# A change to a kernel

A Trainium2 kernel in Tile. Each change is traced through the code before it is run; then its result is given, and at the end why.

## The inputs

From the reference program:

~~~python
kernel_name = 'mk_conv_preact_d2_conv_nchw32_f4a4f8'
def setup_inputs(seed: int = 0):
    np.random.seed(seed)
    _w = jnp.asarray
    def _rec_inputs():
        import jax
        import jax.numpy as jnp
        _gk = jax.random.key(seed)
        x = 0.007807 + 0.1251 * jax.random.normal(jax.random.fold_in(_gk, 1), (32, 32, 128, 128), jnp.float32)
        return x
    x = _rec_inputs()
    def _L0_conv_setup():
        import jax, jax.numpy as jnp
        import numpy as np
        NUM_ITER = 5
        B_S, C, N_C = (32, 32, 128)
        key = jax.random.key(seed)
        X = jax.random.normal(key, (B_S, C, N_C, N_C), dtype=jnp.float32)
        A = jnp.einsum('bcij,bckj->bcik', X, X) / N_C
        A = A + 0.001 * jnp.eye(N_C, dtype=jnp.float32)
        return {'A': A}
    _L0_conv_all = _L0_conv_setup()
    _L0_conv_in = {k: v for k, v in _L0_conv_all.items() if k in ()}
    del _L0_conv_all
    def _L1_conv_setup():
        import jax, jax.numpy as jnp
        import numpy as np
        M1 = 32
        M2 = 32
        key = jax.random.key(seed)
        k1, k2, k3 = jax.random.split(key, 3)
        in_ch, out_ch = (32, 32)
        scale = 1.0 / (in_ch * out_ch)
        x = jax.random.normal(k1, (8, in_ch, 256, 256), dtype=jnp.float32)
        weights1 = scale * jax.random.uniform(k2, (in_ch, out_ch, M1, M2), dtype=jnp.float32)
        weights2 = scale * jax.random.uniform(k3, (in_ch, out_ch, M1, M2), dtype=jnp.float32)
        return {'x': x, 'weights1': weights1, 'weights2': weights2}
    _L1_conv_all = _L1_conv_setup()
    _L1_conv_in = {k: v for k, v in _L1_conv_all.items() if k in ('weights1', 'weights2', )}
    del _L1_conv_all
    return {
        "x": x,
        "L1_conv_weights1": _L1_conv_in["weights1"],
        "L1_conv_weights2": _L1_conv_in["weights2"],
    }
~~~

## The kernel

This version passes the check below. Lines that stand in the diff are not repeated here, as marked.

~~~python
from contextlib import ExitStack
import concourse.bass as bass
import concourse.tile as tile
from concourse import mybir
from concourse.masks import make_identity
from concourse._compat import with_exitstack
F32 = mybir.dt.float32
AF = mybir.ActivationFunctionType
ALU = mybir.AluOpType
AX = mybir.AxisListType
PSUM = bass.MemoryType.PSUM
DRAM = bass.MemoryType.DRAM
P = 128
B = 32
# ... lines 15 to 362 stand in the diff
    n = np.arange(P)
# ... lines 364 to 390 stand in the diff
~~~

## The check

Each version is built for the chip and then run in the instruction-level simulator with its race detector on. The run must end, and the outputs must be finite and agree with the reference within bounds. A version can fail by a data race, a semaphore race, a deadlock, NaN or inf, wrong values, a read of memory that it has not written, or a refusal by the build. The simulator fills memory that was never written with NaN and refuses most reads of bytes that still belong to an earlier tile. Tile gives a tile its slot at its first write; tiles of one tag take their slots in the order in which the code first writes them, while other ready work may be reordered; a deadlock over slots is found when the kernel is built.

## Change 1, to the kernel above

~~~diff
--- before.py
+++ after.py
@@ -15,348 +15,468 @@
 C = 32
 G = 16
 LANES = 4
-NSTEPS = 5
+GROUPS = (26, 6)
+QA = 3 + 12 ** (1 / 3)
+QR = 2 * QA - 9
+QD = 39 / QA
 EPS = 1e-5
-KIN = 16
+K = 64
+KK = 16
 L = 32
-T_FH = slice(0, 128)
-T_FW = slice(128, 192)
-T_IW = slice(192, 448)
-T_IH = slice(448, 576)
+T_FW = slice(0, 64)
+T_FH = slice(64, 192)
+T_IH = slice(192, 448)
+T_IW = slice(448, 576)
 T_COLS = 576
 @with_exitstack
 def conv_preact_kernel(
     ctx: ExitStack,
     tc: tile.TileContext,
     x: bass.AP,
-    w1: bass.AP,
-    w2: bass.AP,
+    xt_in: bass.AP,
+    wk: bass.AP,
     table: bass.AP,
     out: bass.AP,
 ):
     nc = tc.nc
     const = ctx.enter_context(tc.tile_pool(name="const", bufs=1))
     dram = ctx.enter_context(tc.tile_pool(name="dram", bufs=1, space=DRAM))
-    spec = ctx.enter_context(tc.tile_pool(name="spec", bufs=1))
     tab = const.tile([P, T_COLS], F32, name="tab")
     nc.sync.dma_start(out=tab, in_=table)
     ident = const.tile([P, P], F32, name="ident")
     make_identity(nc, ident)
-    eye15 = const.tile([P, 4, P], F32, name="eye15")
-    for j in range(4):
-        nc.vector.tensor_scalar_mul(eye15[:, j, :], ident, 1.5)
+    eyes = {}
+    for name, f in (("eye15", 1.5), ("eye_d", QD), ("eye_q", 36 / 16)):
+        eyes[name] = const.tile([P, 4, P], F32, name=name)
+        for j in range(4):
+            nc.vector.tensor_scalar_mul(eyes[name][:, j, :], ident, f)
     avg_mean = const.tile([P, P], F32, name="avg_mean")
     nc.vector.memset(avg_mean, -1.0 / 512)
     avg_q = const.tile([P, P], F32, name="avg_q")
     nc.vector.memset(avg_q, 1.0 / (P * P))
+    avg_v = const.tile([P, 1], F32, name="avg_v")
+    nc.vector.memset(avg_v, 0.5 / (P * P))
+    avg_0 = const.tile([P, 1], F32, name="avg_0")
+    nc.vector.memset(avg_0, -P * P / 512)
     mid = [dram.tile([P, C, P], F32, name=f"mid{b}", tag=f"mid{b}") for b in range(B)]
-    xs = spec.tile([P, KIN, L, B], F32, name="xs")
-    with ExitStack() as phase:
-        xp = phase.enter_context(tc.tile_pool(name="xp", bufs=3))
-        up = phase.enter_context(tc.tile_pool(name="up", bufs=1))
-        nsp = phase.enter_context(tc.tile_pool(name="nsp", bufs=8))
-        small = phase.enter_context(tc.tile_pool(name="small", bufs=2))
-        ps_ns = phase.enter_context(tc.tile_pool(name="ps_ns", bufs=5, space=PSUM))
-        ps_ax = phase.enter_context(tc.tile_pool(name="ps_ax", bufs=2, space=PSUM))
-        ps_st = phase.enter_context(tc.tile_pool(name="ps_st", bufs=1, space=PSUM))
-        def root(v, n, tag, f=1.0):
-            s0 = small.tile([P, n], F32, tag=f"{tag}_s0", name=f"{tag}_s0")
-            nc.scalar.activation(s0, v, AF.Sqrt, scale=1.0 / (f * f))
-            q = small.tile([P, n], F32, tag=f"{tag}_q", name=f"{tag}_q")
-            nc.vector.reciprocal(q, s0)
-            nc.vector.tensor_mul(q, q, v)
-            nc.vector.scalar_tensor_tensor(q, q, 1.0 / (f * f), s0, ALU.mult, ALU.add)
-            s = small.tile([P, n], F32, tag=f"{tag}_s", name=f"{tag}_s")
-            nc.vector.tensor_scalar_mul(s, q, 0.5 * f)
-            return s
-        def stats(st, tag):
-            f = st.rearrange("p (g c) (e t) -> p g (c e) t", c=2, t=3)
-            ms = small.tile([P, G], F32, tag=f"{tag}_ms", name=f"{tag}_ms")
-            nc.vector.tensor_reduce(ms, f[:, :, :, 1], AX.X, ALU.add)
-            pm = ps_st.tile([P, 64], F32, tag="st", name=f"{tag}_pm")
-            nc.tensor.matmul(pm[:, 0:G], avg_mean, ms, start=True, stop=True)
-            nm = small.tile([P, G], F32, tag=f"{tag}_nm", name=f"{tag}_nm")
-            nc.vector.tensor_copy(nm, pm[:, 0:G])
-            d = small.tile([P, G, 4], F32, tag=f"{tag}_d", name=f"{tag}_d")
-            nc.vector.tensor_tensor(
-                d, f[:, :, :, 1], nm[:, :, None].to_broadcast([P, G, 4]), ALU.add
-            )
-            nc.vector.tensor_mul(d, d, d)
-            nc.vector.scalar_tensor_tensor(
-                d, d, 64.0, f[:, :, :, 2], ALU.mult, ALU.add
-            )
-            q = small.tile([P, C], F32, tag=f"{tag}_qs", name=f"{tag}_qs")
-            nc.vector.tensor_reduce(
-                q, d.rearrange("p g (c e) -> p (g c) e", e=2), AX.X, ALU.add
-            )
-            pq = ps_st.tile([P, 64], F32, tag="st", name=f"{tag}_pq")
-            nc.tensor.matmul(pq[:, 0:C], avg_q, q, start=True, stop=True)
-            return nm, pq[:, 0:C]
-        def prep(b, made):
-            xt = xp.tile([P, C, P], F32, tag="xt", name=f"xt{b}")
-            for i in range(4):
-                nc.sync.dma_start(
-                    out=xt[:, 8 * i : 8 * i + 8, :],
-                    in_=x[b, 8 * i : 8 * i + 8].rearrange("c h w -> h c w"),
-                )
-            yield
-            st = small.tile([P, C, 6], F32, tag="a_st", name=f"a_st{b}")
-            for c in range(C):
-                nc.vector.bn_stats(st[:, c, :], xt[:, c, :])
-                if c % 8 == 7:
+    xs = [dram.tile([KK, P, n, 32], F32, name=f"xs{i}", tag=f"xs{i}") for i, n in enumerate(GROUPS)]
+    od = [
+        dram.tile([n, 2, K, 16, L], F32, name=f"od{i}", tag=f"od{i}") for i, n in enumerate(GROUPS)
+    ]
+    where = [(i, b) for i, n in enumerate(GROUPS) for b in range(n)]
+    sets = ctx.enter_context(tc.tile_pool(name="sets", bufs=1))
+    stp = ctx.enter_context(tc.tile_pool(name="stp", bufs=2))
+    up = ctx.enter_context(tc.tile_pool(name="up", bufs=1))
+    sp = ctx.enter_context(tc.tile_pool(name="sp", bufs=2))
+    small = ctx.enter_context(tc.tile_pool(name="small", bufs=2))
+    modes = ctx.enter_context(tc.tile_pool(name="modes", bufs=1))
+    inv = ctx.enter_context(tc.tile_pool(name="inv", bufs=1))
+    ps_ns = ctx.enter_context(tc.tile_pool(name="ps_ns", bufs=5, space=PSUM))
+    ps_ax = ctx.enter_context(tc.tile_pool(name="ps_ax", bufs=3, space=PSUM))
+    wts = [modes.tile([P, 4, 4, 4, C], F32, name=f"wt{i}") for i in range(2)]
+    xks = [modes.tile([P, B, 32], F32, name=f"xk{i}") for i in range(2)]
+    for t in wts + xks:
+        nc.gpsimd.memset(t, 0.0)
+    def bank(pool=None):
+        if pool is None:
+            pool = ps_ax
+        return pool.tile([P, 4, P], F32, tag="ps", name="ps")
+    def root(v, n, tag, f=1.0):
+        s0 = small.tile([P, n], F32, tag=f"{tag}_s0", name=f"{tag}_s0")
+        nc.scalar.activation(s0, v, AF.Sqrt, scale=1.0 / (f * f))
+        q = small.tile([P, n], F32, tag=f"{tag}_q", name=f"{tag}_q")
+        nc.vector.reciprocal(q, s0)
+        nc.vector.tensor_mul(q, q, v)
+        nc.vector.scalar_tensor_tensor(q, q, 1.0 / (f * f), s0, ALU.mult, ALU.add)
+        s = small.tile([P, n], F32, tag=f"{tag}_s", name=f"{tag}_s")
+        nc.vector.tensor_scalar_mul(s, q, 0.5 * f)
+        return s
+    def moments(st, tag):
+        f = st.rearrange("p (g c) (e t) -> p g (c e) t", c=2, t=3)
+        ms = small.tile([P, G], F32, tag=f"{tag}_ms", name=f"{tag}_ms")
+        nc.vector.tensor_reduce(ms, f[:, :, :, 1], AX.X, ALU.add)
+        pm = bank()[:, 0, 0:G]
+        nc.tensor.matmul(pm, avg_mean, ms, start=True, stop=True)
+        nm = small.tile([P, G], F32, tag=f"{tag}_nm", name=f"{tag}_nm")
+        nc.vector.tensor_copy(nm, pm)
+        d = small.tile([P, G, 4], F32, tag=f"{tag}_d", name=f"{tag}_d")
+        nc.vector.tensor_tensor(
+            d, f[:, :, :, 1], nm[:, :, None].to_broadcast([P, G, 4]), ALU.add
+        )
+        nc.vector.tensor_mul(d, d, d)
+        nc.vector.scalar_tensor_tensor(d, d, 64.0, f[:, :, :, 2], ALU.mult, ALU.add)
+        return ms, nm, d
+    def prep(b, made):
+        st = small.tile([P, C, 6], F32, tag="a_st", name=f"a_st{b}")
+        tiles = []
+        def load(i):
+            t = stp.tile([P, 8, P], F32, tag="xs", name=f"xs{b}_{i}")
+            nc.sync.dma_start(out=t, in_=xt_in[b, :, 8 * i : 8 * i + 8, :])
+            tiles.append(t)
+        load(0)
+        yield
+        for i in range(4):
+            if i < 3:
+                load(i + 1)
+            for c in range(8):
+                nc.vector.bn_stats(st[:, 8 * i + c, :], tiles[i][:, c, :])
+                if c % 4 == 3:
                     yield
-            nm, pq = stats(st, "a")
-            yield
-            v = small.tile([P, C + G], F32, tag="a_v", name=f"a_v{b}")
-            nc.vector.tensor_copy(v[:, 0:C], pq)
-            vg = small.tile([P, G], F32, tag="a_vg", name=f"a_vg{b}")
-            nc.vector.tensor_reduce(
-                vg, v[:, 0:C].rearrange("p (g c) -> p g c", c=2), AX.X, ALU.add
-            )
-            nc.vector.tensor_scalar(v[:, C:], vg, 0.5, EPS, ALU.mult, ALU.add)
-            s = root(v, C + G, "a_r")
-            inv = small.tile([P, C + G], F32, tag="a_inv", name=f"a_inv{b}")
-            nc.vector.reciprocal(inv, s)
-            yield
-            sc = small.tile([P, C], F32, tag="a_sc", name=f"a_sc{b}")
-            nc.vector.tensor_scalar_mul(sc, inv[:, 0:C], 1.0 / P)
-            n = small.tile([P, G, 2], F32, tag="a_n", name=f"a_n{b}")
-            nc.vector.tensor_tensor(
-                n,
-                s[:, 0:C].rearrange("p (g c) -> p g c", c=2),
-                inv[:, C:, None].to_broadcast([P, G, 2]),
+        _, nm, d = moments(st, "a")
+        q = small.tile([P, C], F32, tag="a_qs", name=f"a_qs{b}")
+        nc.vector.tensor_reduce(
+            q, d.rearrange("p g (c e) -> p (g c) e", e=2), AX.X, ALU.add
+        )
+        pq = bank()[:, 0, 0:C]
+        nc.tensor.matmul(pq, avg_q, q, start=True, stop=True)
+        v = small.tile([P, C + G], F32, tag="a_v", name=f"a_v{b}")
+        nc.vector.tensor_copy(v[:, 0:C], pq)
+        yield
+        vg = small.tile([P, G], F32, tag="a_vg", name=f"a_vg{b}")
+        nc.vector.tensor_reduce(
+            vg, v[:, 0:C].rearrange("p (g c) -> p g c", c=2), AX.X, ALU.add
+        )
+        nc.vector.tensor_scalar(v[:, C:], vg, 0.5, EPS, ALU.mult, ALU.add)
+        s = root(v, C + G, "a_r")
+        inv = small.tile([P, C + G], F32, tag="a_inv", name=f"a_inv{b}")
+        nc.vector.reciprocal(inv, s)
+        yield
+        sc = small.tile([P, C], F32, tag="a_sc", name=f"a_sc{b}")
+        nc.vector.tensor_scalar_mul(sc, inv[:, 0:C], 1.0 / P)
+        n = small.tile([P, G, 2], F32, tag="a_n", name=f"a_n{b}")
+        nc.vector.tensor_tensor(
+            n,
+            s[:, 0:C].rearrange("p (g c) -> p g c", c=2),
+            inv[:, C:, None].to_broadcast([P, G, 2]),
+            ALU.mult,
+        )
+        nn = small.tile([P, C], F32, tag="a_nn", name=f"a_nn{b}")
+        nc.vector.tensor_scalar_mul(nn, n.rearrange("p g c -> p (g c)"), float(P))
+        sn = root(nn, C, "a_t")
+        scr = small.tile([P, C], F32, tag="a_scr", name=f"a_scr{b}")
+        nc.vector.tensor_scalar_mul(scr, sc, QR)
+        off = small.tile([P, G, 2], F32, tag="a_off", name=f"a_off{b}")
+        nc.vector.tensor_tensor(
+            off,
+            scr.rearrange("p (g c) -> p g c", c=2),
+            nm[:, :, None].to_broadcast([P, G, 2]),
+            ALU.mult,
+        )
+        made[b] = (nm, sc, sn, scr, off.rearrange("p g c -> p (g c)"))
+        yield
+    def four(tag, bufs):
+        return sets.tile([P, 4, P], F32, tag=tag, name=tag, bufs=bufs)
+    def taken(ps, tag, bufs=4, f=1.0):
+        t = four(tag, bufs)
+        if f == 1.0:
+            nc.scalar.copy(t, ps)
+        else:
+            nc.scalar.mul(t, ps, f)
+        return t
+    def plus(ps, f, t, tag, bufs=4):
+        s = four(tag, bufs)
+        nc.vector.scalar_tensor_tensor(s, ps, f, t, ALU.mult, ALU.add)
+        return s
+    def products(lhsT, rhs):
+        ps = bank(ps_ns)
+        for j in range(4):
+            nc.tensor.matmul(ps[:, j, :], lhsT[:, j, :], rhs[:, j, :], start=True, stop=True)
+        return ps
+    def transposed(t, pool=None):
+        ps = bank(pool)
+        for j in range(4):
+            nc.tensor.transpose(ps[:, j, :], t[:, j, :], ident)
+        return ps
+    raw = {}
+    def fetch(b, g):
+        xt, t = four("xt", 10), four("b", 5)
+        nc.sync.dma_start(out=xt, in_=xt_in[b, :, 4 * g : 4 * g + 4, :])
+        nc.sync.dma_start(out=t, in_=x[b, 4 * g : 4 * g + 4].rearrange("c h w -> h c w"))
+        raw[b, g] = xt, t
+    def staged(b, g, nm, sc, sn, scr, off):
+        chans = range(4 * g, 4 * g + 4)
+        m = four("x", 5)
+        xt, mb = raw.pop((b, g))
+        for j, c in enumerate(chans):
+            nc.gpsimd.tensor_scalar(
+                m[:, j, :],
+                xt[:, j, :],
+                nm[:, c // 2 : c // 2 + 1],
+                sc[:, c : c + 1],
+                ALU.add,
                 ALU.mult,
             )
-            nn = small.tile([P, C], F32, tag="a_nn", name=f"a_nn{b}")
-            nc.vector.tensor_scalar_mul(nn, n.rearrange("p g c -> p (g c)"), float(P))
-            sn = root(nn, C, "a_t")
-            made[b] = (xt, nm, sc, sn)
+            nc.scalar.activation(
+                mb[:, j, :],
+                mb[:, j, :],
+                AF.Identity,
+                bias=off[:, c : c + 1],
+                scale=scr[:, c : c + 1],
+            )
+        r = four("r", 5)
+        nc.gpsimd.tensor_tensor(r, mb, eyes["eye_d"], ALU.add)
+        return xt, m, mb, r
+    def quartic(m, mb, r):
+        v = plus(products(mb, m), -1 / (QA * QR), m, "v")
+        yield
+        w = plus(transposed(v, ps_ns), -QA, r, "w", 3)
+        yield
+        q = plus(products(v, w), -QA / 16, eyes["eye_q"], "q")
+        yield
+        return q
+    def newton(g, sn, xt, m, mb, r):
+        q = yield from quartic(m, mb, r)
+        y = taken(products(q, m), "y")
+        yield
+        m = taken(products(q, y), "m")
+        yield
+        mb = taken(transposed(m, ps_ns), "mb", 2, QR)
+        r = four("r", 5)
+        nc.gpsimd.tensor_tensor(r, mb, eyes["eye_d"], ALU.add)
+        yield
+        q = yield from quartic(m, mb, r)
+        pw, py = products(q, m), products(q, y)
+        w, y = taken(pw, "t", 3), taken(py, "y4", 2)
+        yield
+        t = plus(products(w, q), -0.5, eyes["eye15"], "t", 3)
+        yield
+        ps = products(t, y)
+        for j in range(4):
+            c = 4 * g + j
+            nc.vector.scalar_tensor_tensor(
+                xt[:, j, :], ps[:, j, :], sn[:, c : c + 1], xt[:, j, :], ALU.mult, ALU.add
+            )
+        yield
+    def forward(b, q, u, st, pair):
+        ps = bank()
+        for i, xt in enumerate(pair):
+            nc.tensor.matmul(ps[64 * i : 64 * i + 64], tab[:, T_FW], xt, start=True, stop=True)
+        sw = four("sw", 2)
+        nc.scalar.copy(sw, ps)
+        for i, xt in enumerate(pair):
+            nc.sync.dma_start(out=mid[b][:, 8 * q + 4 * i : 8 * q + 4 * i + 4, :], in_=xt)
+        for j in range(4):
+            nc.vector.bn_stats(st[:, 8 * q + j, :], pair[0][:, j, :])
+        yield
+        ps = transposed(sw)
+        for i in range(2):
+            c = 8 * q + 4 * i
+            nc.scalar.copy(
+                u[:, :, :, c : c + 4].rearrange("h s l c -> h (s l) c"),
+                ps[:, :, 64 * i : 64 * i + 64].rearrange("h c m -> h m c"),
+            )
+        for j in range(4):
+            nc.vector.bn_stats(st[:, 8 * q + 4 + j, :], pair[1][:, j, :])
+        yield
+    def spectrum(b, u, st):
+        uv = u.rearrange("h s (t e l) c -> h s e t (l c)", e=2, l=4)
+        ps = bank()
+        for s in range(2):
+            for e in range(2):
+                nc.tensor.matmul(
+                    ps[64 * e : 64 * e + 64],
+                    tab[:, T_FH.start + s * K : T_FH.start + (s + 1) * K],
+                    uv[:, s, e],
+                    start=(s == 0),
+                    stop=(s == 1),
+                )
+        z = four("z", 1)
+        nc.scalar.copy(z, ps)
+        yield
+        ms, _, d = moments(st, "b")
+        yield
+        q = small.tile([P, G], F32, tag="b_qs", name=f"b_qs{b}")
+        nc.vector.tensor_reduce(q, d, AX.X, ALU.add)
+        qr = small.tile([P, 4, G, 2], F32, tag="b_qr", name=f"b_qr{b}")
+        nc.vector.tensor_copy(qr, q[:, None, :, None].to_broadcast([P, 4, G, 2]))
+        mr = small.tile([P, G, 2], F32, tag="b_mr", name=f"b_mr{b}")
+        nc.vector.tensor_copy(mr, ms[:, :, None].to_broadcast([P, G, 2]))
+        pv = bank()[:, 0, :]
+        nc.tensor.matmul(
+            pv[:, 0:1], qr.rearrange("p l g c -> p (l g c)"), avg_v, start=True, stop=True
+        )
+        nc.tensor.matmul(
+            pv[0:C, 1:2], mr.rearrange("p g c -> p (g c)"), avg_0, start=True, stop=True
+        )
+        v = small.tile([P, 2], F32, tag="b_v", name=f"b_v{b}")
+        nc.vector.tensor_scalar(v[:, 0:1], pv[:, 0:1], 1.0, EPS, ALU.mult, ALU.add)
+        nc.vector.tensor_copy(v[0:C, 1:2], pv[0:C, 1:2])
+        yield
+        s = root(v[:, 0:1], 1, "b_r", 256.0)
+        r = small.tile([P, 1], F32, tag="b_inv", name=f"b_inv{b}")
+        nc.vector.reciprocal(r, s)
+        yield
+        ps = transposed(z)
+        spec = sp.tile([P, KK, 4, 8], F32, tag="spec", name=f"spec{b}")
+        nc.scalar.activation(
+            spec.rearrange("p k q t -> p t q k"),
+            ps.rearrange("p t (e q k) -> p (t e) q k", e=2, q=4),
+            AF.Identity,
+            scale=r,
+        )
+        nc.vector.scalar_tensor_tensor(
+            spec[0:C, 0, 0, 0:1], v[0:C, 1:2], r[0:C], spec[0:C, 0, 0, 0:1], ALU.mult, ALU.add
+        )
+        yield
+        i, j = where[b]
+        nc.sync.dma_start(
+            out=xs[i][:, :, j, :].rearrange("k p m -> p k m"),
+            in_=spec.rearrange("p k q t -> p k (q t)"),
+        )
+        yield
+    def mode_products(i):
+        n = GROUPS[i]
+        def load(step):
+            kk, h = divmod(step, 2)
+            wt = wts[step % 2]
+            for l4 in range(4):
+                rows = slice(32 * l4, 32 * l4 + 32)
+                nc.sync.dma_start(out=wt[rows, l4], in_=wk[kk, h, rows])
+            if not h:
+                nc.sync.dma_start(out=xks[kk % 2][:, 0:n, :], in_=xs[i][kk])
+        load(0)
+        for step in range(2 * KK):
             yield
-        def bank(pool, tag):
-            return pool.tile([P, 4, P], F32, tag=tag, name=tag)
-        def three_less(ps, tag, bufs):
-            t = nsp.tile([P, 4, P], F32, tag=tag, name=tag, bufs=bufs)
-            nc.vector.scalar_tensor_tensor(t, ps, -0.5, eye15, ALU.mult, ALU.add)
-            return t
-        def taken(ps, tag, bufs):
-            t = nsp.tile([P, 4, P], F32, tag=tag, name=tag, bufs=bufs)
-            nc.scalar.copy(t, ps)
-            return t
-        def products(lhsT, rhs):
-            ps = bank(ps_ns, "ns")
+            kk, h = divmod(step, 2)
+            wt, xk = wts[step % 2], xks[kk % 2]
+            if step + 1 < 2 * KK:
+                load(step + 1)
+            if not h:
+                om = modes.tile([P, C, L], F32, tag="om", name=f"om{i}_{kk}", bufs=2)
+            pm = bank()
+            for t in range(4):
+                for q in range(4):
+                    nc.tensor.matmul(
+                        pm[32 * q : 32 * q + 32, t, :],
+                        xk[:, :, 8 * q + 4 * h + t],
+                        wt[:, :, q, t, :],
+                        start=True,
+                        stop=True,
+                    )
+            src = pm.rearrange("p t (l o) -> p o (t l)", l=4)
+            dst = om[:, :, 16 * h : 16 * h + 16]
+            nc.scalar.copy(dst, src)
+            if h:
+                yield
+                for q in range(4):
+                    nc.sync.dma_start(
+                        out=od[i][:, :, KK * q + kk],
+                        in_=om[32 * q : 32 * q + n].rearrange("b (e o) l -> b e o l", e=2),
+                    )
+        yield
+    def inverse(b):
+        g, n = where[b]
+        ob = inv.tile([P, 16, L], F32, tag="ob", name=f"ob{b}", bufs=2)
+        nc.sync.dma_start(out=ob, in_=od[g][n].rearrange("e k o l -> (e k) o l"))
+        yield
+        for d in range(2):
+            pg = [bank() for _ in range(2)]
             for j in range(4):
-                nc.tensor.matmul(
-                    ps[:, j, :], lhsT[:, j, :], rhs[:, j, :], start=True, stop=True
-                )
-            return ps
-        def transposed(t):
-            ps = bank(ps_ns, "ns")
-            for j in range(4):
-                nc.tensor.transpose(ps[:, j, :], t[:, j, :], ident)
-            return ps
-        def newton(g, xt, nm, sc, sn):
-            chans = range(4 * g, 4 * g + 4)
-            y = nsp.tile([P, 4, P], F32, tag="y", name="y0")
-            for j, c in enumerate(chans):
-                nc.gpsimd.tensor_scalar(
-                    y[:, j, :],
-                    xt[:, c, :],
-                    nm[:, c // 2 : c // 2 + 1],
-                    sc[:, c : c + 1],
-                    ALU.add,
-                    ALU.mult,
-                )
-            yield
-            zt = three_less(transposed(y), "zt", 8)
-            yield
-            y = taken(products(zt, y), "y", 8)
-            yield
-            for _ in range(NSTEPS - 2):
-                t = three_less(products(zt, y), "t", 5)
-                yield
-                tt = taken(transposed(t), "tt", 5)
-                yield
-                py, pz = products(tt, y), products(t, zt)
-                y, zt = taken(py, "y", 8), taken(pz, "zt", 8)
-                yield
-            tt = three_less(products(y, zt), "tt", 5)
-            yield
-            ps = products(tt, y)
-            for j, c in enumerate(chans):
-                nc.vector.scalar_tensor_tensor(
-                    xt[:, c, :], ps[:, j, :], sn[:, c : c + 1], xt[:, c, :], ALU.mult, ALU.add
-                )
-            yield
-        def post(b, xt):
-            nc.sync.dma_start(out=mid[b], in_=xt)
-            st = small.tile([P, C, 6], F32, tag="b_st", name=f"b_st{b}")
-            for c in range(C):
-                nc.vector.bn_stats(st[:, c, :], xt[:, c, :])
-                if c % 8 == 7:
-                    yield
-            nm, pq = stats(st, "b")
-            yield
-            vg = small.tile([P, G], F32, tag="b_vg", name=f"b_vg{b}")
-            nc.vector.tensor_reduce(
-                vg, pq.rearrange("p (g c) -> p g c", c=2), AX.X, ALU.add
-            )
-            v = small.tile([P, G], F32, tag="b_v", name=f"b_v{b}")
-            nc.vector.tensor_scalar(v, vg, 0.5, EPS, ALU.mult, ALU.add)
-            s = root(v, G, "b_r", 256.0)
-            r = small.tile([P, G], F32, tag="b_inv", name=f"b_inv{b}")
-            nc.vector.reciprocal(r, s)
-            yield
-            u = up.tile([P, P, C], F32, tag="u", name=f"u{b}")
-            for q in range(C // 4):
-                xn = nsp.tile([P, 4, P], F32, tag="xn", name=f"xn{b}_{q}", bufs=2)
                 for i in range(2):
-                    g = 2 * q + i
-                    nc.gpsimd.tensor_scalar(
-                        xn[:, 2 * i : 2 * i + 2, :],
-                        xt[:, 2 * g : 2 * g + 2, :],
-                        nm[:, g : g + 1],
-                        r[:, g : g + 1],
-                        ALU.add,
-                        ALU.mult,
-                    )
-                yield
-                ps = bank(ps_ax, "ax")
-                for j in range(4):
-                    nc.tensor.matmul(
-                        ps[:, j, :], xn[:, j, :], tab[:, T_FH], start=True, stop=True
-                    )
-                nc.scalar.copy(u[:, :, 4 * q : 4 * q + 4], ps.rearrange("w c m -> w m c"))
-            yield
-            uv = u.rearrange("w (s k r) c -> w s k (r c)", s=2, r=4)
-            ps = ps_ax.tile([P, KIN, L], F32, tag="ax", name=f"f{b}")
-            for kin in range(KIN):
-                for s in range(2):
-                    nc.tensor.matmul(
-                        ps[:, kin, :],
-                        uv[:, s, kin, :],
-                        tab[:, T_FW.start + s * L : T_FW.start + (s + 1) * L],
-                        start=(s == 0),
-                        stop=(s == 1),
-                    )
-                if kin % 4 == 3:
-                    yield
-            nc.vector.tensor_copy(xs[:, :, :, b], ps)
-            yield
-        made = {}
-        back = []
-        for _ in prep(0, made):
-            pass
-        lanes = [None] * LANES
-        left = [C // 4] * B
-        todo = [(b, g) for b in range(B) for g in range(C // 4)]
-        rounds = 0
-        while todo or any(lanes) or back:
-            for i in range(LANES):
-                if lanes[i] is None and todo and rounds >= 3 * i:
-                    b, g = todo.pop(0)
-                    if g == 0:
-                        while b not in made:
-                            if next(back[0], back) is back:
-                                back.pop(0)
-                        if b + 1 < B:
-                            back.append(prep(b + 1, made))
-                    lanes[i] = (b, newton(g, *made[b]))
-                if lanes[i] is not None:
-                    b, steps = lanes[i]
-                    if next(steps, lanes) is lanes:
-                        lanes[i] = None
-                        left[b] -= 1
-                        if not left[b]:
-                            back.append(post(b, made[b][0]))
-            rounds += 1
-            if back and next(back[0], back) is back:
-                back.pop(0)
-    opool = ctx.enter_context(tc.tile_pool(name="opool", bufs=1))
-    ot = opool.tile([P, 8, 4 * KIN, B], F32, name="ot")
-    with ExitStack() as phase:
-        wp = phase.enter_context(tc.tile_pool(name="wp", bufs=2))
-        mp = phase.enter_context(tc.tile_pool(name="mp", bufs=2))
-        ps_m = phase.enter_context(tc.tile_pool(name="ps_m", bufs=1, space=PSUM))
-        ps_t = phase.enter_context(tc.tile_pool(name="ps_t", bufs=3, space=PSUM))
-        for kq in range(4):
-            wt = wp.tile([P, C, 4, L], F32, tag="wt", name=f"wt{kq}")
-            for r in range(4):
-                src = (w1, w2)[r // 2]
-                k0 = (r % 2) * KIN + 4 * kq
-                nc.sync.dma_start(
-                    out=wt[32 * r : 32 * r + 32], in_=src[:, :, k0 : k0 + 4, :]
-                )
-            om = mp.tile([P, 4, 8, 4, L], F32, tag="om", name=f"om{kq}")
-            for lh in range(2):
-                pm = [
-                    ps_m.tile([P, 16, C], F32, tag=f"pm{r}", name=f"pm{kq}_{lh}_{r}")
-                    for r in range(4)
-                ]
-                for k4 in range(4):
-                    for l in range(16):
-                        for r in range(4):
+                    for s in range(2):
+                        for e in range(2):
+                            col = 64 * i + 32 * s
+                            rows = slice(64 * e, 64 * e + 64)
                             nc.tensor.matmul(
-                                pm[r][32 * k4 : 32 * k4 + 32, l, :],
-                                xs[32 * r : 32 * r + 32, 4 * kq + k4, 16 * lh + l, :],
-                                wt[32 * r : 32 * r + 32, :, k4, 16 * lh + l],
+                                pg[e][col : col + 32, j, :],
+                                ob[rows, 8 * d + 4 * i + j, :],
+                                tab[rows, T_IH.start + s * P : T_IH.start + (s + 1) * P],
                                 start=True,
                                 stop=True,
                             )
-                for r in range(4):
-                    src = pm[r].rearrange("p l (o4 og) -> p og o4 l", o4=4)
-                    dst = om[:, r, :, :, 16 * lh : 16 * lh + 16]
-                    if r % 2:
-                        nc.vector.tensor_copy(dst, src)
-                    else:
-                        nc.scalar.copy(dst, src)
-            for r in range(4):
-                omr = om[:, r].rearrange("p og o4 l -> p og (o4 l)")
-                for h in range(2):
-                    pt = ps_t.tile([P, 4, 4, B], F32, tag="pt", name=f"pt{kq}_{r}_{h}")
-                    for i in range(4):
-                        nc.tensor.transpose(pt[:, i].rearrange("p k b -> p (k b)"), omr[:, 4 * h + i, :], ident)
-                    k0 = KIN * r + 4 * kq
-                    dst = ot[:, 4 * h : 4 * h + 4, k0 : k0 + 4, :]
-                    if h:
-                        nc.vector.tensor_copy(dst, pt)
-                    else:
-                        nc.scalar.copy(dst, pt)
-    with ExitStack() as phase:
-        gp = phase.enter_context(tc.tile_pool(name="gp", bufs=8))
-        yp = phase.enter_context(tc.tile_pool(name="yp", bufs=3))
-        ps_g = phase.enter_context(tc.tile_pool(name="ps_g", bufs=1, space=PSUM))
-        ps_y = phase.enter_context(tc.tile_pool(name="ps_y", bufs=4, space=PSUM))
+            gts, yts = [], []
+            for e in range(2):
+                gts.append(inv.tile([P, 4, P], F32, tag="gt", name=f"gt{b}_{d}_{e}", bufs=2))
+                nc.scalar.copy(gts[e], pg[e])
+                for i in range(2):
+                    o = 16 * e + 8 * d + 4 * i
+                    tag, bufs = spare[o // 4 % len(spare)]
+                    y = (sets if tag == "xt" else inv).tile(
+                        [P, 4, P], F32, tag=tag, name=f"yt{b}_{o}", bufs=bufs
+                    )
+                    nc.sync.dma_start(out=y, in_=mid[b][:, o : o + 4, :])
+                    yts.append((o, y))
+            yield
+            for e in range(2):
+                py = [bank() for _ in range(2)]
+                for i in range(2):
+                    rows = slice(64 * i, 64 * i + 64)
+                    nc.tensor.matmul(
+                        py[i], tab[rows, T_IW], gts[e][rows], start=True, stop=True
+                    )
+                for i in range(2):
+                    y = yts[2 * e + i][1]
+                    nc.vector.tensor_add(y, py[i], y)
+                yield
+                for o, y in yts[2 * e : 2 * e + 2]:
+                    nc.sync.dma_start(out=out[b, :, o : o + 4, :], in_=y)
+    made = {}
+    preps = []
+    posts = []
+    specs = []
+    backs = []
+    def step(queue):
+        if queue and next(queue[0], queue) is queue:
+            queue.pop(0)
+    spare = [("yt", 7)]
+    lanes = [None] * LANES
+    todo = [(b, g) for b in range(B) for g in range(C // 4)]
+    fetches = list(todo)
+    stages = list(todo)
+    ready = []
+    ended = {}
+    def stage():
+        b, g = stages.pop(0)
+        if g == 0:
+            while b not in made:
+                step(preps)
+            if b + 1 < B:
+                preps.append(prep(b + 1, made))
+        ready.append(staged(b, g, *made[b]))
+        if fetches:
+            fetch(*fetches.pop(0))
+    def end(b, g, xt):
+        if g == 0:
+            u = up.tile([P, 2, L, C], F32, tag="u", name=f"u{b}")
+            st = small.tile([P, C, 6], F32, tag="b_st", name=f"b_st{b}")
+            ended[b] = (u, st, [])
+        u, st, done = ended[b]
+        done.append(xt)
+        if g % 2:
+            posts.append(forward(b, g // 2, u, st, done[-2:]))
+        if g == C // 4 - 1:
+            specs.append(spectrum(b, u, st))
+            i, n = where[b]
+            if n == GROUPS[i] - 1:
+                specs.append(follow(i))
+    def follow(i):
+        backs.append(mode_products(i))
         for b in range(B):
-            xt = yp.tile([P, C, P], F32, tag="xt", name=f"yt{b}")
-            nc.sync.dma_start(out=xt, in_=mid[b])
-            for h in range(2):
-                pg = [
-                    ps_g.tile([P, 4, P], F32, tag=f"pg{q}", name=f"pg{b}_{h}_{q}")
-                    for q in range(4)
-                ]
-                for i in range(4):
-                    for s in range(2):
-                        for o4 in range(4):
-                            rows = slice(32 * o4, 32 * o4 + 32)
-                            nc.tensor.matmul(
-                                pg[o4][64 * s : 64 * s + 64, i, :],
-                                ot[rows, 4 * h + i, :, b],
-                                tab[rows, T_IW.start + s * P : T_IW.start + (s + 1) * P],
-                                start=True,
-                                stop=True,
-                            )
-                for o4 in range(4):
-                    gt = gp.tile([P, 4, P], F32, tag="gt", name=f"gt{b}_{h}_{o4}")
-                    nc.scalar.copy(gt, pg[o4])
-                    py = ps_y.tile([P, 4, P], F32, tag="py", name=f"py{b}_{h}_{o4}")
-                    nc.tensor.matmul(py, tab[:, T_IH], gt, start=True, stop=True)
-                    o = 8 * o4 + 4 * h
-                    nc.vector.tensor_add(xt[:, o : o + 4, :], py, xt[:, o : o + 4, :])
-            for i in range(2):
-                nc.scalar.dma_start(
-                    out=out[b, 16 * i : 16 * i + 16].rearrange("c h w -> h c w"),
-                    in_=xt[:, 16 * i : 16 * i + 16, :],
-                )
+            if where[b][0] == i:
+                backs.append(inverse(b))
+        yield
+    preps.append(prep(0, made))
+    fetch(*fetches.pop(0))
+    stage()
+    rounds = 0
+    while todo or any(lanes) or posts or specs or backs:
+        if not todo and not any(lanes):
+            spare = [("yt", 7), ("xt", 10)]
+        for i in range(LANES):
+            if lanes[i] is None and todo and rounds >= 3 * i:
+                b, g = todo.pop(0)
+                xt = ready[0][0]
+                lanes[i] = (b, g, xt, newton(g, made[b][2], *ready.pop(0)))
+                if stages:
+                    stage()
+            if lanes[i] is not None:
+                b, g, xt, steps = lanes[i]
+                if next(steps, lanes) is lanes:
+                    lanes[i] = None
+                    end(b, g, xt)
+            for queue in ((backs,), (preps,), (backs, specs), (posts,))[i]:
+                step(queue)
+        rounds += 1
 def _table():
     import numpy as np
     k = np.concatenate([np.arange(32), np.arange(96, 128)])
@@ -364,27 +484,33 @@
     row = 2 * np.pi * (np.outer(n, k) % P) / P
     col = 2 * np.pi * (np.outer(n, np.arange(L)) % P) / P
     t = np.zeros((P, T_COLS))
-    rows = np.stack([np.cos(row), np.sin(row)]).reshape(2, P, 4, KIN)
-    t[:, T_FH] = rows.transpose(1, 0, 3, 2).reshape(P, P)
-    t[:, T_IH] = rows.transpose(0, 2, 3, 1).reshape(P, P)
-    t[:, T_FW] = np.concatenate([np.cos(col), -np.sin(col)], 1)
-    t[:, T_IW] = np.tile(np.concatenate([np.cos(col).T, -np.sin(col).T], 1) / (P * P), (4, 1))
+    t[:, T_FW] = np.concatenate([np.cos(col), np.sin(col)], 1)
+    t[:, T_FH] = np.concatenate([np.cos(row), -np.sin(row)], 1)
+    t[:, T_IH] = np.tile(np.concatenate([np.cos(row).T, np.sin(row).T], 1), (2, 1))
+    t[:, T_IW] = np.tile(np.concatenate([np.cos(col).T, -np.sin(col).T], 0) / (P * P), (2, 1))
     return t.astype(np.float32)
-_INS = ["x", "L1_conv_weights1", "L1_conv_weights2"]
-_OUT = (B, C, P, P)
+_OUT = (B, P, C, P)
 def kernel(**inputs):
     import numpy as np
     import concourse.bacc as bacc
     from concourse.bass_utils import run_bass_kernel_spmd
     nc = bacc.Bacc("TRN2", target_bir_lowering=False, num_devices=1)
-    arrays = {f"in_{n}": np.ascontiguousarray(inputs[n]) for n in _INS}
-    arrays["in_table"] = _table()
-    args = [
-        nc.dram_tensor(n, a.shape, mybir.dt.from_np(a.dtype), kind="ExternalInput").ap()
+    x = np.ascontiguousarray(inputs["x"])
+    w = np.stack([np.asarray(inputs[f"L1_conv_weights{i}"]) for i in (1, 2)])
+    w = w.reshape(2, C, C, 2, KK, 2, 4, 4).transpose(4, 5, 7, 1, 0, 3, 6, 2)
+    arrays = {
+        "in_x": x,
+        "in_xt": np.ascontiguousarray(x.transpose(0, 3, 1, 2)),
+        "in_wk": np.ascontiguousarray(w).reshape(KK, 2, P, 4, 4, C),
+        "in_table": _table(),
+    }
+    aps = {
+        n: nc.dram_tensor(n, a.shape, mybir.dt.from_np(a.dtype), kind="ExternalInput").ap()
         for n, a in arrays.items()
-    ]
+    }
+    args = [aps[f"in_{n}"] for n in ("x", "xt", "wk", "table")]
     args.append(nc.dram_tensor("out", _OUT, F32, kind="ExternalOutput").ap())
     with tile.TileContext(nc) as tc:
         conv_preact_kernel(tc, *args)
     r = run_bass_kernel_spmd(nc, [arrays], core_ids=[0])
-    return r.results[0]["out"]
+    return np.ascontiguousarray(r.results[0]["out"].transpose(0, 2, 3, 1))
~~~

### Trace

1. Hunks in order.
- Constants: `GROUPS = (26, 6)`, QA/QR/QD, `KK`, new `T_*` columns (total still 576).
- Setup: `eyes`, `avg_v`, `avg_0`; DRAM tiles `mid`, `xs0/xs1`, `od0/od1`; pools `sets`, `stp`, `up` (bufs=1), `sp`, `small`, `modes`, `inv`; PSUM `ps_ns` 5 and `ps_ax` 3; `wts`, `xks` zeroed.
- `root`, `moments`, `prep`: statistics from `xt_in`, streamed through `stp`.
- `fetch`, `staged`, `quartic`, `newton`: quartic iteration in place of the coupled one, tags of `sets`.
- `forward`, `spectrum`: W transform per pair of four-channel `xt` tiles into `u`, H transform into `spec`, then DRAM `xs`.
- `mode_products`, `inverse`: weights, `od`, inverse transforms, output.
- Scheduler: queues `preps`, `posts`, `specs`, `backs` stepped inside the lane loop.
- `_table`, `kernel`: new tables, host layouts, output transposed on the host.

2. Space. `sets` holds 10+5+5+5+4+3+4+4+4+2+3+2+2+1 = 54 slots of 2048 B = 110592 B. Others: const about 10048, `stp` 8192, `up` 8192, `sp` 4096, `modes` 16384+8192+8192 = 32768, `inv` 4096+4096+14336 = 22528, `small` about 10688. The total is about 207104 B. The Trainium skill's SBUF page gives about 208 KiB = 212992 B usable, so it fits. PSUM is 5+3 = 8 banks, exactly full.

3. Tables. `T_FW` takes cos and sin of `col` (64 columns), `T_FH` cos and -sin of `row` (128 columns), so the sum over s gives cos·cos − sin·sin, the same real part as before. `T_IH` is `[64, 256]` tiled twice to 128 rows, `T_IW` is `[64, 128]` tiled twice. All shapes close.

4. Mode layout. After `transposed(z)`, partitions are (l c), and `spec` has k64 = 16q + kk and t' = 2t + e, so the column is 4t' + l. `mode_products` reads `xk[:, :, 8 * q + 4 * h + t]`, with t' = 4h + t. The host's `transpose(4, 5, 7, 1, 0, 3, 6, 2)` gives (kk, h, l, i, s, khalf, t, o), so partition (l i) and q = 2s + khalf agree. `wt` is block diagonal because only `wt[rows, l4]` is loaded over the memset zero. Rows 26 to 31 of `xk` are zero from `nc.gpsimd.memset(t, 0.0)`. This closes.

5. Inverse. `ob` has partitions (e k), the two row tiles e = 0, 1 write separate banks `pg[e]`, and `py[i]` likewise has one bank per row tile. `gt` rows are (i, s, l), matching `tab[rows, T_IW]`. The output is `[w, o, h]`, put back by `transpose(0, 2, 3, 1)`. No same-bank write from two row tiles appears.

6. `newton` length. `quartic` yields three times. Yields in total: 3, then y, m, mb (6), a second quartic (9), w/y4 (10), t (11), final (12). The thirteenth call ends it. Lane 0 takes g0 at round 0 and ends at round 12, taking g4 at 13. Lane 3 takes g3 at round 9, ends at 21, takes g7 at 22 and ends at 34. Lanes 1 and 2 take g5 at 16 and g6 at 19, ending at 28 and 31. Ends therefore come in the order of g, and `done[-2:]` is the right pair. The question of a wrong pair closes there.

7. Who writes `u` before `spectrum` reads it? `forward` writes it only in its second step:
`ps = transposed(sw)` then `nc.scalar.copy(u[:, :, :, c : c + 4]...` for c = 8q and 8q + 4.
For q = 3 these are channels 24 to 31. `spectrum` reads all 32 channels in its first step, before any yield: `uv[:, s, e]` as the moving operand of four matmuls, with (l c) spanning every c.

At `end(0, 7, xt)`, `posts.append(forward(...))` and `specs.append(spectrum(b, u, st))` run in the same call, with nothing tying the second to the first's finish.

8. Rounds by hand for b = 0. `forward(0, 2)` is appended at round 28 (lane 1) and stepped at i = 3 in rounds 28, 29 and 30, so `posts` is empty by round 34.
- Round 34, i = 3: lane 3 ends g7; `forward(0, 3)` and `spectrum(0)` are queued; then `(posts,)` is stepped, running step one of `forward`: matmuls into `ps`, the copy to `sw`, the mid stores, four `bn_stats`. No write to `u`.
- Round 35, i = 2: `(backs, specs)` is stepped; `backs` is empty and `specs[0]` is `spectrum(0)`. Its four matmuls read `u` here.
- Round 35, i = 3: `(posts,)` is stepped; only now come the copies into channels 24 to 31 of `u`.

So the code issues the read one queue earlier than the write. Could `specs` hold an older generator that delays it? Not at b = 0: nothing was appended before round 34.

9. Could the scheduler put the copies first? Tile tracks dependencies in the order of the code, so this pair is a read followed by a write, and the copies have to wait for the matmuls. No reordering repairs it.

10. What do the bytes hold? `up` has bufs=1, tag `u`, and no memset of `u` exists; the only writers are `forward`'s copies. For b = 0 channels 24 to 31 have never been written, so the matmul takes the NaN fill. For b = 1, should the run get that far, lane 3 again owns g = 7 and the same order holds unless `specs` is delayed; the bytes then still belong to image 0's tile.

11. Are the statistics hit too? `moments(st, "b")` is in `spectrum`'s second step, round 36 at i = 2. `nc.vector.bn_stats(st[:, 8 * q + 4 + j, :], ...)` for q = 3 runs in round 35 at i = 3, so that read is one round late enough. The fault is confined to `u`.

12. Remaining places, briefly. `xt` slots: one fetched, one ready, four in lanes and about three ended come to nine of ten, so no certain slot cycle shows. `pv` has two `start=True` matmuls on disjoint columns; the second clears only bits, as the Trainium skill's PSUM page says, and nothing accumulates afterwards. GpSimd touches only SBUF tiles.

13. Weighing. No build refusal or deadlock was found. The certain fault is the read of channels 24 to 31 of `u` in image 0's `spectrum`, ahead of their only writer. It is a read of never-written memory; NaN in `z` is its consequence, and the later images' stale-tile read is the same kind. The forecast is a failure by an unwritten read, with the NaN it produces as the nearest alternative label.

Verdict before the run: it reads memory that it has not written, or goes out of bounds (chance of passing: 4 in 100).

### Result

The version read memory that it had not written, or went out of bounds.

~~~text
RuntimeError: Attempt to read data for sbuf tensor u0_623 (id: 112) accessed memory that's partially uninitialized
~~~

## Trying a fix

Steps 7, 8 and 10 found this fault. The message's `u0_623` is `u0`, image 0's tile of tag `u`; its uninitialized part is channels 24 to 31. `spectrum` must wait until the pending `forward` has left `posts`; waiting there leaves the queue order intact.

~~~diff
--- before.py
+++ after.py
@@ -270,4 +270,6 @@
         yield
     def spectrum(b, u, st):
+        while posts:
+            yield
         uv = u.rearrange("h s (t e l) c -> h s e t (l c)", e=2, l=4)
         ps = bank()
~~~

`forward(0, 3)` leaves `posts` in round 36, so `spectrum(0)` reads `u` in round 37, after all eight channel groups are written. Image 1 first writes `u` in round 42, so the single slot is read in time, and later images repeat this every 26 rounds. No tile is added. The risk left is a fault or an accuracy miss in `mode_products` or `inverse`, which the failing run hid; their layouts and slot counts close by hand. Chance of passing: 86 in 100.

The patched version passed the check.

The run confirms that the guard ends the refused read, with no tile added; the patched version was not run on a chip. `while posts: yield` cures the fault: `spectrum` issues its matmuls after the last copies. It gives up one round more than needed, reading in round 37 where 36 would do. A bare `yield` at the head of `spectrum` would also serve at the present round counts, but would rest on them.

## Why change 1 failed

The deciding rule is Tile's: it orders conflicting accesses to a tile as the code issues them. A read issued before its writer gets no wait for it.

Before the change, `post` was one generator: it issued every copy into `u` and then the matmuls on `uv`, so its own sequence kept the order. The change split that work between `posts` and `specs`.

A chip would be harmed too (not run): image 0 would transform leftover bytes, and later images the previous image's channels 24 to 31.

The trace in hindsight. The forecast of the trace was right and so was its cause. Step 8 decided it, and its rounds recount; step 9 rightly denied that Tile could reorder the pair.

A detail is false: steps 10 and 13 let the matmul take the NaN fill into `z`, but the simulator refused the read itself, so no NaN was carried on. The space total of 207104 B recounts.

Step 12 rested on an estimate, "come to nine of ten". The patched version leaves those tags and counts alone, so its pass settles that no slot cycle arises there. It also settles, in the simulator, the layouts of steps 3 to 5. What step 10 says of image 1 was not run, since the failure stops at image 0. The trace named no second fault, and the patched version met none.

To carry over. When work is split into generators stepped from several queues, find the round and queue position of the last writer's step and of the reader's first step; appending the consumer in the same call as the producer orders nothing if the consumer's queue is stepped sooner.
